# A change to a kernel

A Trainium2 kernel in raw Bass. Each change is traced through the code before it is run; then its result is given, and at the end why.

## The inputs

The reference program's inputs, by name, type and shape:

~~~text
x: float32 [50000, 64]
src: int32 [25000]
dst: int32 [25000]
edge_attr_64: float32 [25000, 64]
L0_gnn_eps: float32 [1]
L0_gnn_W1: float32 [64, 128]
L0_gnn_b1: float32 [128]
L0_gnn_gamma1: float32 [128]
L0_gnn_beta1: float32 [128]
L0_gnn_W2: float32 [128, 64]
L0_gnn_b2: float32 [64]
L0_gnn_gamma2: float32 [64]
L0_gnn_beta2: float32 [64]
L1_gnn_lin1_w: float32 [3, 64, 64]
L1_gnn_lin2_w: float32 [3, 64, 64]
L1_gnn_root_w: float32 [3, 64, 64]
L1_gnn_root_b: float32 [3, 64]
L1_gnn_final_w: float32 [64, 256]
L1_gnn_final_b: float32 [64]
~~~

## The kernel

This version passes the check below. Parts that the changes do not touch are left out, as marked.

~~~python
from contextlib import ExitStack
import concourse.bass as bass
from concourse import mybir
F32 = mybir.dt.float32
BF16 = mybir.dt.bfloat16
I32 = mybir.dt.int32
ALU = mybir.AluOpType
ACT = mybir.ActivationFunctionType
AX_X = mybir.AxisListType.X
P = 128
D = 64
N = 50000
E = 25000
C = 196
U = 14
J = 8
G = 49
# ... lines 18 to 21 left out
LAYERS = 3
# ... lines 23 to 28 left out
def wait_apart(eng, sem, value, passed):
    eng.wait_ge(sem, value)
    eng.sem_inc(passed, 1)
class Chain:
    def __init__(self, eng, sem):
        self.eng, self.sem, self.n = eng, sem, 0
    def add(self, ins):
# ... lines 36 to 38 left out
    def link(self, ins):
        self.add(ins)
        self.eng.wait_ge(self.sem, self.n)
class Scope:
    count = 0
    def __init__(self, nc, name):
        Scope.count += 1
        self.nc, self.name, self.ctx = nc, f"{name}{Scope.count}", ExitStack()
        self.sems = []
# ... lines 48 to 55 left out
    def sb(self, name, shape, dt=F32):
        return self.ctx.enter_context(self.nc.sbuf_tensor(f"{self.name}_{name}", shape, dt))
    def ps(self, name, shape, dt=F32):
        return self.ctx.enter_context(self.nc.psum_tensor(f"{self.name}_ps_{name}", shape, dt))
    def sem(self, name):
        self.sems.append(self.nc.alloc_semaphore(name=f"{self.name}_sem_{name}"))
        return self.sems[-1]
def sort_edges(nc, k, src, dst):
    vec, pe = nc.vector, nc.tensor
    with Scope(nc, "sort") as s:
# ... lines 66 to 107 left out
        ends = s.sb("ends", [P, 2, 2, C])
# ... lines 109 to 112 left out
        loaded = s.sem("loaded")
# ... lines 114 to 118 left out
        used = s.sem("used")
        counted = s.sem("counted")
# ... lines 121 to 137 left out
            def _(sp):
                sp.wait_ge(memset_done, 2)
                for ends_of, at in ((dst, key[0]), (src, key[1])):
                    sp.dma_start(at[0:127, :], ends_of[0:127 * C].rearrange("(p c) -> p c", c=C)).then_inc(loaded, 16)
                    sp.dma_start(at[127:128, 0:E - 127 * C], ends_of[127 * C:E].rearrange("(p c) -> p c", p=1)).then_inc(loaded, 16)
            @block.gpsimd
            def _(pool):
                nc.gpsimd.iota(iota_i[:, :], [[1, T]], base=0, channel_multiplier=0).then_inc(iota_done, 1)
                nc.gpsimd.iota(iotap_i[:, :], [[1, 1]], base=0, channel_multiplier=1).then_inc(iota_done, 1)
                nc.gpsimd.iota(edge_i[:, :], [[1, C]], base=0, channel_multiplier=C).then_inc(iota_done, 1)
# ... lines 148 to 347 left out
def by_group(eng, body, late=0):
# ... lines 349 to 355 left out
def past(g, n):
    return not isinstance(g, int) or g >= n
def back(stage, eng, g, s, lag):
    if not isinstance(g, int) or 0 <= g - lag < G:
        stage(eng, g - lag, (s - lag) % 4)
def uses(g, s):
    return (g - s % 2) * 8 + 16
def rows(table, g):
    v = table.rearrange("(g p f) d -> g p (f d)", p=P, f=J)
    return v[bass.ds(g, 1), :, :].rearrange("a p f -> (a p) f")
# ... lines 366 to 371 left out
class Norm:
    def __init__(self, nc, k, s, stored):
        self.nc, self.k, self.stored = nc, k, stored
# ... lines 375 to 378 left out
        self.mean = s.sb("mean", [P, 2, J])
# ... lines 380 to 389 left out
        self.h_done = s.sem("h_done")
# ... lines 391 to 405 left out
    def deviation(self, act, g, s):
        act.wait_ge(self.var_done, g + 1)
        self.nc.scalar.activation(self.std[:, s % 2, :], self.var[:, s % 2, :], ACT.Sqrt, bias=self.k.eps[:, 0:1], scale=1.0 / D).then_inc(self.std_done, 1)
    def scale(self, dve, g, s):
        dve.wait_ge(self.std_done, g + 1)
        self.nc.vector.reciprocal(self.rstd[:, s % 2, :], self.std[:, s % 2, :]).then_inc(self.rstd_done, 1)
        if past(g, 2):
            dve.wait_ge(self.stored[s % 2], uses(g, s) - 16)
        dve.wait_ge(self.rstd_done, g + 1)
        self.nc.vector.scalar_tensor_tensor(out=self.h[:, s % 2], in0=self.cent[:, s], scalar=0.0, in1=self.rstd[:, s % 2, :].unsqueeze(2).to_broadcast([P, J, D]), op0=ALU.max, op1=ALU.mult).then_inc(self.h_done, 1)
def tiles(ap):
    return ap.rearrange("p (j d) -> p j d", d=D)
def all_stored(eng, stored):
    eng.wait_ge(stored[0], (G + 1) // 2 * 16)
    eng.wait_ge(stored[1], G // 2 * 16)
def normalise_input(nc, k, x, table):
    with Scope(nc, "ln") as s:
# ... lines 423 to 428 stand in the diff
            def _(sp):
                def load(g, s):
                    if past(g, 2):
                        sp.wait_ge(nm.cent_done, g - 1)
                    sp.dma_start(xin[0:lanes(g), s % 2, :], outer_rows(nc, x, g)).then_inc(loaded[s % 2], 16)
                by_group(sp, load)
            @block.vector
            def _(dve):
                def add_up(dve, g, s):
                    dve.wait_ge(loaded[s % 2], uses(g, s))
                    nm.add_up(dve, g, s, tiles(xin[:, s % 2, :]))
                def group(g, s):
                    back(nm.scale, dve, g, s, 2)
                    back(add_up, dve, g, s, 0)
                    back(nm.variance, dve, g, s, 1)
                    back(lambda dve, g, s: nm.center(dve, g, s, tiles(xin[:, s % 2, :])), dve, g, s, 0)
                by_group(dve, group, 2)
            @block.scalar
            def _(act):
                def group(g, s):
                    back(nm.deviation, act, g, s, 1)
                    back(nm.square, act, g, s, 0)
                by_group(act, group, 1)
# ... lines 452 to 464 stand in the diff
        self.msg = s.sb("msg", [P, 2, B * D])
        self.oh = s.sb("oh_b", [P, 2, B, P])
        self.ps_r = s.ps("r", [P, 512])
        self.indexed = s.sem("indexed")
        self.indices_seen = s.sem("indices_seen")
        self.landed = [s.sem(f"landed{u}") for u in range(4)]
        self.taken = s.sem("taken")
        self.made = s.sem("made")
        self.staged = s.sem("staged")
        self.kept = s.sem("kept")
# ... lines 475 to 480 stand in the diff
            self.ps_m = s.ps("m", [P, 512])
            self.rows_kept = s.sem("rows_kept")
            self.rows_seen = s.sem("rows_seen")
        else:
            self.attr = s.sb("attr", [P, 4, B * D])
            self.numbers = s.sb("numbers", [P, 4, B], I32)
    def gather(self, pool, g, s):
# ... lines 488 to 492 left out
        nc.gpsimd.tensor_copy(self.idx[:, s, :], k.other[:, self.d, bass.ds(B * g, B)]).then_inc(self.indexed, 1)
        wait_apart(pool, self.indexed, g + 1, self.indices_seen)
        for q in range(B):
            nc.gpsimd.indirect_dma_start(out=self.land[:, s, q * D:(q + 1) * D], out_offset=None, in_=self.table, in_offset=bass.IndirectOffsetOnAxis(ap=self.idx[:, s, q:q + 1], axis=0)).then_inc(self.landed[s], 16)
            if self.edge_attr is not None:
                nc.gpsimd.indirect_dma_start(out=self.attr[:, s, q * D:(q + 1) * D], out_offset=None, in_=self.edge_attr, in_offset=bass.IndirectOffsetOnAxis(ap=self.numbers[:, s, q:q + 1], axis=0)).then_inc(self.landed[s], 16)
    def turn(self, t, g, s):
# ... lines 500 to 505 left out
    def keep_rows(self, act, g, s):
        act.wait_ge(self.taken, g + 1)
        if past(g, 2):
            act.wait_ge(self.made, g - 1)
        self.nc.scalar.copy(self.rows_t[:, s % 2, :], self.ps_t[0:D, :]).then_inc(self.rows_kept, 1)
    def transform(self, t, g, s):
        t.wait_ge(self.rows_kept, g + 1)
        if past(g, 1):
            t.wait_ge(self.kept, g)
        for q in range(B):
            last = self.nc.tensor.matmul(self.ps_m[:, q * D:(q + 1) * D], self.rows_t[:, s % 2, q * P:(q + 1) * P], self.weights, start=True, stop=True)
        last.then_inc(self.made, 1)
    def keep(self, act, g, s):
        act.wait_ge(self.made, g + 1)
# ... lines 520 to 526 stand in the diff
            dve.wait_ge(self.kept, g - 1)
            dve.wait_ge(self.summed, g - 1)
# ... lines 529 to 535 stand in the diff
        self.nc.vector.tensor_tensor(self.oh[:, s % 2], self.k.iota[:, 0:P].unsqueeze(1).to_broadcast([P, B, P]),
                                     self.k.pb[:, self.d, bass.ds(g * B, B)].unsqueeze(2).to_broadcast([P, B, P]), ALU.is_equal).then_inc(self.hot, 1)
    def sum_up(self, t, g, s):
        t.wait_ge(self.staged if self.edge_attr is None else self.taken, g + 1)
        t.wait_ge(self.hot, g + 1)
        if past(g, 1):
            t.wait_ge(self.sums_kept, g)
        for q in range(B):
            last = self.nc.tensor.matmul(self.ps_r[:, q * D:(q + 1) * D], self.oh[:, s % 2, q, :], self.msg[:, s % 2, q * D:(q + 1) * D], start=True, stop=True)
# ... lines 545 to 563 stand in the diff
    def one_hot(self, dve, g, s):
        if past(g, 2):
            dve.wait_ge(self.tiles_done, g - 1)
        self.nc.vector.tensor_tensor(self.oh[:, s % 2], self.k.iota[:, 0:P].unsqueeze(1).to_broadcast([P, J, P]),
                                     self.k.pa[:, self.d, bass.ds(g * J, J)].unsqueeze(2).to_broadcast([P, J, P]), ALU.is_equal).then_inc(self.hot, 1)
    def sum_tiles(self, t, g, s):
        k, nc = self.k, self.nc
        _, offs = nc.values_load_multi_w_load_instructions(
            k.offs[0:1, self.d, bass.ds(g * J, J), :].rearrange("p t w -> p (t w)"), engines=[mybir.EngineType.PE], min_val=0, max_val=C * D,
            skip_runtime_bounds_check_because="offsets come from ranks clamped to the tables")
        if past(g, 2):
            t.wait_ge(self.mean_done, g - 1)
# ... lines 576 to 611 stand in the diff
        with nc.Block() as block:
            @block.gpsimd
            def _(pool):
                by_group(pool, lambda g, s: ck.gather(pool, g, s))
            @block.tensor
            def _(t):
                by_group(t, lambda g, s: ck.sum_up(t, g, s))
            @block.scalar
            def _(act):
                def group(g, s):
                    ck.keep_added(act, g, s)
                    ck.keep_sums(act, g, s)
                by_group(act, group)
            @block.vector
            def _(dve):
                def group(g, s):
# ... lines 628 to 659 stand in the diff
                by_group(pool, lambda g, s: ck.gather(pool, g, s))
            @block.tensor
# ... lines 662 to 680 stand in the diff
            @block.vector
# ... lines 682 to 704 stand in the diff
    def turn(self, t, g, s, x):
        if past(g, 1):
            wait_apart(t, self.kept, 2 * g, self.passed)
        for j in range(J):
            last = self.nc.tensor.transpose(self.ps[j // 4][0:D, (j % 4) * P:(j % 4 + 1) * P], x[:, j * D:(j + 1) * D], self.k.ident[:, :])
            if j % 4 == 3:
                last.then_inc(self.turned, 1)
# ... lines 712 to 724 stand in the diff
        self.ps = [s.ps(f"w{i}", [P, 512]) for i in range(2)]
        self.h_loaded = [s.sem(f"h_loaded{i}") for i in range(2)]
        self.y_loaded = [s.sem(f"y_loaded{i}") for i in range(4)]
        self.y_stored = [s.sem(f"y_stored{i}") for i in range(4)]
        self.z_stored = [s.sem(f"z_stored{i}") for i in range(2)]
        self.product_done = s.sem("product_done")
        self.half_added = s.sem("half_added")
        self.seen = s.sem("root_seen")
    def load(self, sp, g, s):
        if past(g, 2):
            sp.wait_ge(self.tn.turned, 2 * g - 2)
        sp.dma_start(self.hin[:, s % 2, :], rows(self.h_tab, g)).then_inc(self.h_loaded[s % 2], 16)
        if past(g, 4):
            sp.wait_ge(self.y_stored[s], (g - s) * 4)
        sp.dma_start(self.y[:, s, :], rows(self.y_tab, g)).then_inc(self.y_loaded[s], 16)
    def turn(self, t, g, s):
# ... lines 741 to 748 stand in the diff
            t.wait_ge(self.tn.kept, 2 * g + h + 1)
# ... lines 750 to 756 stand in the diff
        if past(g, 2) and not self.ends:
            dve.wait_ge(self.z_stored[s % 2], uses(g, s) - 16)
        for h in range(2):
            dve.wait_ge(self.product_done, 2 * g + h + 1)
# ... lines 761 to 764 left out
            self.nc.vector.tensor_tensor(tiles(self.y[:, s, c]), v[:, :, 0:D], tiles(self.y[:, s, c]), ALU.add).then_inc(self.half_added, 1)
    def store(self, sp, g, s):
        sp.wait_ge(self.half_added, 2 * g + 2)
        if self.ends:
            sp.dma_start(outer_rows(self.nc, self.out, g), self.y[0:lanes(g), s, :]).then_inc(self.y_stored[s], 16)
        else:
            sp.dma_start(rows(self.y_tab, g), self.y[:, s, :]).then_inc(self.y_stored[s], 16)
            sp.dma_start(rows(self.z_tab, g), self.z[:, s % 2, :]).then_inc(self.z_stored[s % 2], 16)
    def end(self, sp):
        for s in range(4):
            sp.wait_ge(self.y_stored[s], ((G - 1 - s) // 4 + 1) * 16)
        if not self.ends:
            all_stored(sp, self.z_stored)
def last_product(nc, k, h_tab, y_tab, out):
    with Scope(nc, "last") as s:
        rt = Root(nc, k, s, LAYERS, h_tab, None, y_tab, out)
        with nc.Block() as block:
            @block.sync
            def _(sp):
                def group(g, s):
                    back(rt.load, sp, g, s, 0)
                    back(rt.store, sp, g, s, 2)
                by_group(sp, group, 2)
                rt.end(sp)
            @block.tensor
            def _(t):
                def group(g, s):
                    back(rt.turn, t, g, s, 0)
                    back(rt.product, t, g, s, 1)
                by_group(t, group, 1)
            @block.scalar
            def _(act):
                by_group(act, lambda g, s: rt.keep(act, g, s))
            @block.vector
            def _(dve):
# ... lines 800 to 813 stand in the diff
        rooted = s.sem("rooted")
        with nc.Block() as block:
            @block.sync
            def _(sp):
                def load(g, s):
                    if past(g, 2):
                        sp.wait_ge(mixed, g - 1)
                    sp.dma_start(hin[:, s % 2, :], rows(k.tab[0], g)).then_inc(loaded[s % 2], 16)
                by_group(sp, load)
            @block.tensor
            def _(t):
                def turn(t, g, s):
                    t.wait_ge(mixed, g + 1)
                    tn.turn(t, g, s, hp[:, s % 2, :])
                def product(t, g, s):
                    for h in range(2):
                        t.wait_ge(tn.kept, 2 * g + h + 1)
                        if past(g, 1):
                            t.wait_ge(counted, 2 * g + h - 1)
                        nc.tensor.matmul(ps_z[h][:, :], k.w1[:, :], tn.sb[:, s % 2, h * 512:(h + 1) * 512], start=True, stop=True).then_inc(made, 1)
                def group(g, s):
                    back(tl.sum_tiles, t, g, s, 0)
                    back(product, t, g, s, 2)
                    back(turn, t, g, s, 1)
                by_group(t, group, 2)
            @block.scalar
            def _(act):
                def store(g, s):
                    if past(g, 2):
                        act.wait_ge(stored[s % 2], uses(g, s) - 16)
                        act.wait_ge(made, 2 * g - 2)
                    tn.keep(act, g, s)
# ... lines 846 to 852 stand in the diff
                def mix(dve, g, s):
                    dve.wait_ge(loaded[s % 2], uses(g, s))
# ... lines 855 to 868 stand in the diff
        dve.wait_ge(made, 2 * g + h + 1)
        if last_group:
            for j in range(4):
                last = nc.vector.bn_stats(stats[0:parts, 2 * (G - 1) + h * 4 + j, :], ps[h][0:parts, j * P:j * P + LAST])
# ... lines 873 to 898 stand in the diff
        first_done = s.sem("first_done")
# ... lines 900 to 905 stand in the diff
        def at(g):
            return z_t[bass.ds(g, 1), :, :].rearrange("a f n -> (a f) n")
        with nc.Block() as block:
            @block.sync
            def _(sp):
                def load(g, s):
                    if past(g, 2):
                        sp.wait_ge(first_done, 2 * g - 2)
                    sp.dma_start(hp[:, s % 2, :], at(g)).then_inc(loaded[s % 2], 16)
                by_group(sp, load)
            @block.tensor
            def _(t):
                def early(t, g, s):
                    t.wait_ge(loaded[s % 2], uses(g, s))
# ... lines 920 to 923 left out
                def late(t, g, s):
                    for h in range(2):
                        t.wait_ge(relued, 2 * g + h + 1)
                        if past(g, 1):
                            t.wait_ge(copied, 2 * g + h - 1)
                        nc.tensor.matmul(ps_z[h][0:D, :], k.w2[:, :], a1[:, s % 2, h * 512:(h + 1) * 512], start=True, stop=True).then_inc(made, 1)
                def group(g, s):
                    back(early, t, g, s, 0)
                    back(late, t, g, s, 1)
                by_group(t, group, 1)
            @block.scalar
            def _(act):
                def group(g, s):
                    for h in range(2):
                        act.wait_ge(first_done, 2 * g + h + 1)
                        if past(g, 2):
# ... lines 940 to 960 stand in the diff
def finish_first(nc, k, x, z_t, y_tab, h_tab):
    with Scope(nc, "fin") as s:
        z = s.sb("z", [D, 2, J * P])
# ... lines 964 to 968 left out
        z_loaded = [s.sem(f"z_loaded{i}") for i in range(2)]
        x_loaded = [s.sem(f"x_loaded{i}") for i in range(2)]
        h_stored = [s.sem(f"h_stored{i}") for i in range(2)]
        y_stored = [s.sem(f"y_stored{i}") for i in range(2)]
        relued = s.sem("relued")
        back_done = s.sem("back_done")
# ... lines 975 to 980 stand in the diff
            def _(sp):
                def load(g, s):
                    if past(g, 2):
                        sp.wait_ge(relued, g - 1)
                    sp.dma_start(z[:, s % 2, :], z_t[bass.ds(g, 1), :, :].rearrange("a f n -> (a f) n")).then_inc(z_loaded[s % 2], 16)
                    if past(g, 2):
                        sp.wait_ge(added, g - 1)
# ... lines 988 to 990 left out
            def _(act):
                def relu(act, g, s):
                    act.wait_ge(z_loaded[s % 2], uses(g, s))
# ... lines 994 to 996 left out
                def group(g, s):
                    back(relu, act, g, s, 0)
                    back(nm.square, act, g, s, 1)
                    back(nm.deviation, act, g, s, 2)
                by_group(act, group, 2)
            @block.tensor
            def _(t):
                def group(g, s):
# ... lines 1005 to 1012 left out
            def _(dve):
                def add(dve, g, s):
                    dve.wait_ge(back_done, g + 1)
                    dve.wait_ge(x_loaded[s % 2], uses(g, s))
                    nc.vector.tensor_tensor(x1[:, s % 2, :], xin[:, s % 2, :], ps_b[s % 2][:, :], ALU.add).then_inc(added, 1)
                def normal(dve, g, s):
                    dve.wait_ge(added, g + 1)
                    nm.add_up(dve, g, s, tiles(x1[:, s % 2, :]))
                    if past(g, 2):
                        dve.wait_ge(y_stored[s % 2], uses(g, s) - 16)
                    nc.vector.tensor_tensor(tiles(y[:, s % 2, :]), tiles(x1[:, s % 2, :]), k.final_b[:, :].unsqueeze(1).to_broadcast([P, J, D]), ALU.add).then_inc(y_done, 1)
                    nm.center(dve, g, s, tiles(x1[:, s % 2, :]))
                def group(g, s):
                    back(add, dve, g, s, 0)
                    back(nm.variance, dve, g, s, 2)
                    back(normal, dve, g, s, 1)
                    back(nm.scale, dve, g, s, 3)
                by_group(dve, group, 3)
# ... lines 1031 to 1041 stand in the diff
                        store(g, s)
                    else:
                        back(store_h, pool, g, s, 2)
                by_group(pool, group, 2)
                all_stored(pool, h_stored)
                all_stored(pool, y_stored)
def load_parameters(nc, k, a):
    with Scope(nc, "par") as s:
        wn = s.sb("wn", [D, 13, D])
        ps = [s.ps(f"w{i}", [P, 512]) for i in range(2)]
        loaded = s.sem("loaded")
# ... lines 1053 to 1057 left out
        with nc.Block() as block:
            @block.sync
            def _(sp):
                def load(to, of):
                    n[0] += 1
                    sp.dma_start(to, of).then_inc(loaded, 16)
# ... lines 1064 to 1076 left out
            def _(t):
                t.wait_ge(loaded, 16 * 17)
                for i in range(13):
                    last = nc.tensor.transpose(ps[i // 8][0:D, (i % 8) * D:(i % 8 + 1) * D], wn[:, i, :], k.ident[0:D, 0:D])
                last.then_inc(turned, 1)
# ... lines 1082 to 1093 left out
class Kept:
    def __init__(self, s):
# ... lines 1096 to 1103 left out
        self.keep = s.sb("keep", [P, 2, C])
        self.offs = s.sb("offs", [1, 2, T, 2], I32)
        self.w1 = s.sb("w1", [D, 2 * D])
        self.w2 = s.sb("w2", [2 * D, D])
        self.wt = s.sb("wt", [D, 13, D])
        self.b1, self.gamma1, self.beta1, self.scale1, self.shift1 = (
            s.sb(name, [2 * D, 1]) for name in ("b1", "gamma1", "beta1", "scale1", "shift1"))
        self.b2, self.gamma2, self.beta2, self.scale2, self.shift2 = (
            s.sb(name, [D, 1]) for name in ("b2", "gamma2", "beta2", "scale2", "shift2"))
# ... lines 1113 to 1120 stand in the diff
            return self.wt[:, 6, :]
        return self.wt[:, 2 * layer:2 * layer + 2, :].rearrange("p a d -> p (a d)")
def build(nc, a, out):
    with Scope(nc, "kept") as s:
        k = Kept(s)
# ... lines 1126 to 1150 stand in the diff
def kernel(**inputs):
    import numpy as np
    import concourse.bacc as bacc
    from concourse.bass_utils import run_bass_kernel_spmd
# ... lines 1155 to 1163 left out
~~~

## The check

Each version is built for the chip and then run in the instruction-level simulator with its race detector on. The run must end, and the outputs must be finite and agree with the reference within bounds. A version can fail by a data race, a semaphore race, a deadlock, NaN or inf, wrong values, a read of memory that it has not written, or a refusal by the build. The simulator fills memory that was never written with NaN and refuses most reads of bytes that still belong to an earlier tile. The race detector takes semaphore waits and drains, with what follows from them, as order. Queue order serves between TensorE's matmuls and transposes, except in the row-tile case below; on another engine it does not order a compute instruction's write after an earlier compute instruction's read, whatever the distance. It also counts as data races, when nothing orders them, two engines on one PSUM bank and 32-partition quadrant, reads included; two matmuls from different row tiles of one tiling mode into one bank and quadrant; and two Pool instructions in which different Q7 cores both read or both write the same 16 partitions, the cores being counted from each operand's start partition. A wait on an engine's compute instruction covers its earlier compute instructions. Most reads of SBUF or PSUM bytes last written under another tensor's name are refused, padding included.

## Change 1, to the kernel above

~~~diff
--- before.py
+++ after.py
@@ -423,6 +423,7 @@
         xin = s.sb("xin", [P, 2, J * D])
         loaded = [s.sem(f"loaded{i}") for i in range(2)]
         stored = [s.sem(f"stored{i}") for i in range(2)]
+        store_seen = s.sem("store_seen")
         nm = Norm(nc, k, s, stored)
         with nc.Block() as block:
             @block.sync
@@ -452,13 +453,14 @@
             @block.gpsimd
             def _(pool):
                 def store(g, s):
-                    pool.wait_ge(nm.h_done, g + 1)
+                    wait_apart(pool, nm.h_done, g + 1, store_seen)
                     pool.dma_start(rows(table, g), nm.h[:, s % 2].rearrange("p j d -> p (j d)")).then_inc(stored[s % 2], 16)
                 by_group(pool, store)
                 all_stored(pool, stored)
 B = C // G
 class Chunks:
-    def __init__(self, nc, k, s, d, table, weights=None, edge_attr=None):
+    def __init__(self, nc, k, s, d, table, weights=None, edge_attr=None, spill=None):
+        self.spill = spill
         self.nc, self.k, self.d, self.table, self.weights, self.edge_attr = nc, k, d, table, weights, edge_attr
         self.land = s.sb("land", [P, 4, B * D])
         self.idx = s.sb("idx", [P, 4, B], I32)
@@ -475,6 +477,9 @@
         self.hot = s.sem("chunk_hot")
         self.summed = s.sem("summed")
         self.sums_kept = s.sem("sums_kept")
+        if spill is not None:
+            self.sums = s.sb("sums", [P, 2, B * D])
+            self.spilled = [s.sem(f"spilled{i}") for i in range(2)]
         if edge_attr is None:
             self.rows_t = s.sb("rows_t", [D, 2, B * P])
             self.ps_t = s.ps("t", [P, 512])
@@ -520,7 +525,7 @@
         if past(g, 2):
             act.wait_ge(self.summed, g - 1)
         self.nc.scalar.copy(self.msg[:, s % 2, :], self.ps_m[:, 0:B * D]).then_inc(self.staged, 1)
-        self.nc.scalar.copy(self.k.msg[:, bass.ds(g * (B * D), B * D)], self.ps_m[:, 0:B * D]).then_inc(self.kept, 1)
+        self.nc.scalar.copy(self.k.msg[self.d][:, bass.ds(g * (B * D), B * D)], self.ps_m[:, 0:B * D]).then_inc(self.kept, 1)
     def add_attr(self, dve, g, s):
         dve.wait_ge(self.landed[s], (g - s) * 8 * B + 32 * B)
         if past(g, 2):
@@ -529,7 +534,7 @@
         self.nc.vector.tensor_tensor(self.msg[:, s % 2, :], self.land[:, s, :], self.attr[:, s, :], ALU.add).then_inc(self.taken, 1)
     def keep_added(self, act, g, s):
         act.wait_ge(self.taken, g + 1)
-        self.nc.scalar.copy(self.k.msg[:, bass.ds(g * (B * D), B * D)], self.msg[:, s % 2, :]).then_inc(self.kept, 1)
+        self.nc.scalar.copy(self.k.msg[self.d][:, bass.ds(g * (B * D), B * D)], self.msg[:, s % 2, :]).then_inc(self.kept, 1)
     def one_hot(self, dve, g, s):
         if past(g, 2):
             dve.wait_ge(self.summed, g - 1)
@@ -545,19 +550,28 @@
         last.then_inc(self.summed, 1)
     def keep_sums(self, act, g, s):
         act.wait_ge(self.summed, g + 1)
-        self.nc.scalar.copy(self.k.carry[:, bass.ds(g * (B * D) + D, B * D)], self.ps_r[:, 0:B * D]).then_inc(self.sums_kept, 1)
-    def carry(self, dve):
-        dve.wait_ge(self.sums_kept, G)
-        self.nc.vector.memset(self.k.carry[:, 0:D], 0.0)
-        sums = self.k.carry[:, D:(C + 1) * D].rearrange("p (c f) -> p f c", f=D)
-        for f in range(D):
-            self.nc.vector.tensor_tensor_scan(sums[:, f, :], self.k.keep[:, self.d, :], sums[:, f, :], 0.0, ALU.mult, ALU.add)
+        if self.spill is not None:
+            if past(g, 2):
+                act.wait_ge(self.spilled[s % 2], uses(g, s) - 16)
+            to = self.sums[:, s % 2, :]
+        else:
+            to = self.k.carry[:, bass.ds(g * (B * D) + D, B * D)]
+        self.nc.scalar.copy(to, self.ps_r[:, 0:B * D]).then_inc(self.sums_kept, 1)
+    def spill_sums(self, sp, g, s):
+        sp.wait_ge(self.sums_kept, g + 1)
+        sp.dma_start(self.spill[:, bass.ds(g * (B * D), B * D)], self.sums[:, s % 2, :]).then_inc(self.spilled[s % 2], 16)
+def carry_over(nc, k, d):
+    nc.vector.memset(k.carry[:, 0:D], 0.0)
+    sums = k.carry[:, D:(C + 1) * D].rearrange("p (c f) -> p f c", f=D)
+    for f in range(D):
+        last = nc.vector.tensor_tensor_scan(sums[:, f, :], k.keep[:, d, :], sums[:, f, :], 0.0, ALU.mult, ALU.add)
+    return last
 class Tiles:
-    def __init__(self, nc, k, s, d):
-        self.nc, self.k, self.d = nc, k, d
+    def __init__(self, nc, k, s, d, used):
+        self.nc, self.k, self.d, self.used = nc, k, d, used
         self.oh = s.sb("oh", [P, 2, J, P])
         self.ps = [s.ps(f"agg{i}", [P, 512]) for i in range(2)]
-        self.agg = s.sb("agg", [P, 2, J * D])
+        self.agg = s.sb("agg", [P, J * D])
         self.hot = s.sem("hot")
         self.tiles_done = s.sem("tiles_done")
         self.mean_done = s.sem("tile_mean_done")
@@ -576,36 +590,41 @@
         t.wait_ge(self.hot, g + 1)
         for j in range(J):
             o = self.ps[s % 2][:, j * D:(j + 1) * D]
-            nc.tensor.matmul(o, self.oh[:, s % 2, j, :], k.msg[:, bass.ds(offs[2 * j], D)], start=True, stop=False)
+            nc.tensor.matmul(o, self.oh[:, s % 2, j, :], k.msg[self.d][:, bass.ds(offs[2 * j], D)], start=True, stop=False)
             last = nc.tensor.matmul(o, k.ident[:, :], k.carry[:, bass.ds(offs[2 * j + 1], D)], start=False, stop=True)
         last.then_inc(self.tiles_done, 1)
     def mean(self, dve, g, s):
+        if past(g, 1):
+            dve.wait_ge(self.used, g)
         dve.wait_ge(self.tiles_done, g + 1)
-        self.nc.vector.tensor_tensor(tiles(self.agg[:, s % 2, :]), tiles(self.ps[s % 2][:, :]),
+        self.nc.vector.tensor_tensor(tiles(self.agg[:, :]), tiles(self.ps[s % 2][:, :]),
                                      self.k.inv[:, self.d, bass.ds(g * J, J)].unsqueeze(2).to_broadcast([P, J, D]), ALU.mult).then_inc(self.mean_done, 1)
 class Combine:
     def __init__(self, nc, k, s, d, z, target, relu):
         self.nc, self.z, self.target, self.relu = nc, z, target, relu
-        self.tl = Tiles(nc, k, s, d)
-        self.zin = s.sb("zin", [P, 2, J * D])
-        self.loaded = [s.sem(f"z_loaded{i}") for i in range(2)]
-        self.stored = [s.sem(f"res_stored{i}") for i in range(2)]
         self.added = s.sem("added")
+        self.tl = Tiles(nc, k, s, d, used=self.added)
+        self.zin = s.sb("zin", [P, 4, J * D])
+        self.loaded = [s.sem(f"z_loaded{i}") for i in range(4)]
+        self.stored = [s.sem(f"res_stored{i}") for i in range(4)]
         self.relued = s.sem("relued")
     def load(self, sp, g, s):
-        if past(g, 2):
-            sp.wait_ge(self.stored[s % 2], uses(g, s) - 16)
-        sp.dma_start(self.zin[:, s % 2, :], rows(self.z, g)).then_inc(self.loaded[s % 2], 16)
+        if past(g, 4):
+            sp.wait_ge(self.stored[s], (g - s) * 4)
+        sp.dma_start(self.zin[:, s, :], rows(self.z, g)).then_inc(self.loaded[s], 16)
     def add(self, dve, g, s):
-        dve.wait_ge(self.loaded[s % 2], uses(g, s))
+        dve.wait_ge(self.loaded[s], (g - s) * 4 + 16)
         dve.wait_ge(self.tl.mean_done, g + 1)
-        self.nc.vector.tensor_tensor(self.zin[:, s % 2, :], self.tl.agg[:, s % 2, :], self.zin[:, s % 2, :], ALU.add).then_inc(self.added, 1)
+        self.nc.vector.tensor_tensor(self.zin[:, s, :], self.tl.agg[:, :], self.zin[:, s, :], ALU.add).then_inc(self.added, 1)
     def store(self, act, g, s):
         act.wait_ge(self.added, g + 1)
         if self.relu:
-            self.nc.scalar.activation(self.zin[:, s % 2, :], self.zin[:, s % 2, :], ACT.Relu).then_inc(self.relued, 1)
+            self.nc.scalar.activation(self.zin[:, s, :], self.zin[:, s, :], ACT.Relu).then_inc(self.relued, 1)
             act.wait_ge(self.relued, g + 1)
-        act.dma_start(rows(self.target, g), self.zin[:, s % 2, :]).then_inc(self.stored[s % 2], 16)
+        act.dma_start(rows(self.target, g), self.zin[:, s, :]).then_inc(self.stored[s], 16)
+    def end(self, act):
+        for s in range(4):
+            act.wait_ge(self.stored[s], ((G - 1 - s) // 4 + 1) * 16)
 def gather_edges_and_attributes(nc, k, table, edge_attr):
     with Scope(nc, "edges") as s:
         ck = Chunks(nc, k, s, 0, table, edge_attr=edge_attr)
@@ -628,32 +647,12 @@
                     ck.one_hot(dve, g, s)
                     ck.add_attr(dve, g, s)
                 by_group(dve, group)
-                ck.carry(dve)
-def combine(nc, k, d, z, target, relu):
-    with Scope(nc, "comb") as s:
-        cb = Combine(nc, k, s, d, z, target, relu)
-        with nc.Block() as block:
-            @block.sync
-            def _(sp):
-                by_group(sp, lambda g, s: cb.load(sp, g, s))
-            @block.tensor
-            def _(t):
-                by_group(t, lambda g, s: cb.tl.sum_tiles(t, g, s))
-            @block.vector
-            def _(dve):
-                def group(g, s):
-                    back(cb.tl.one_hot, dve, g, s, 0)
-                    back(cb.tl.mean, dve, g, s, 1)
-                    back(cb.add, dve, g, s, 1)
-                by_group(dve, group, 1)
-            @block.scalar
-            def _(act):
-                by_group(act, lambda g, s: cb.store(act, g, s))
-                all_stored(act, cb.stored)
-def gather_edges(nc, k, d, table, weights, root=None):
+                dve.wait_ge(ck.sums_kept, G)
+                carry_over(nc, k, ck.d)
+def gather_first(nc, k, layer, h_tab, z_tab, y_tab):
     with Scope(nc, "edges") as s:
-        ck = Chunks(nc, k, s, d, table, weights=weights)
-        rt = Root(nc, k, s, *root) if root else None
+        ck = Chunks(nc, k, s, 0, h_tab, weights=k.wt[:, 7 + layer, :])
+        rt = Root(nc, k, s, layer, h_tab, z_tab, y_tab)
         with nc.Block() as block:
             @block.gpsimd
             def _(pool):
@@ -662,19 +661,16 @@
             def _(t):
                 def group(g, s):
                     back(ck.turn, t, g, s, 0)
-                    if rt:
-                        back(rt.turn, t, g, s, 0)
+                    back(rt.turn, t, g, s, 0)
                     back(ck.transform, t, g, s, 1)
-                    if rt:
-                        back(rt.product, t, g, s, 0)
+                    back(rt.product, t, g, s, 0)
                     back(ck.sum_up, t, g, s, 2)
                 by_group(t, group, 2)
             @block.scalar
             def _(act):
                 def group(g, s):
                     back(ck.keep_rows, act, g, s, 0)
-                    if rt:
-                        back(rt.keep, act, g, s, 0)
+                    back(rt.keep, act, g, s, 0)
                     back(ck.keep, act, g, s, 1)
                     back(ck.keep_sums, act, g, s, 2)
                 by_group(act, group, 2)
@@ -682,23 +678,89 @@
             def _(dve):
                 def group(g, s):
                     back(ck.one_hot, dve, g, s, 0)
-                    if rt:
-                        back(rt.add, dve, g, s, 0)
+                    back(rt.add, dve, g, s, 0)
                 by_group(dve, group)
-                ck.carry(dve)
-            if rt:
-                @block.sync
-                def _(sp):
-                    def group(g, s):
-                        back(rt.load, sp, g, s, 0)
-                        back(rt.store, sp, g, s, 2)
-                    by_group(sp, group, 2)
-                    rt.end(sp)
+                dve.wait_ge(ck.sums_kept, G)
+                carry_over(nc, k, 0)
+            @block.sync
+            def _(sp):
+                def group(g, s):
+                    back(rt.load, sp, g, s, 0)
+                    back(rt.store, sp, g, s, 2)
+                by_group(sp, group, 2)
+                rt.end(sp)
+def gather_second(nc, k, layer, h_tab, z_tab, spill):
+    with Scope(nc, "both") as s:
+        ck = Chunks(nc, k, s, 1, h_tab, weights=k.wt[:, 10 + layer, :], spill=spill)
+        cb = Combine(nc, k, s, 0, z_tab, z_tab, relu=False)
+        with nc.Block() as block:
+            @block.gpsimd
+            def _(pool):
+                by_group(pool, lambda g, s: ck.gather(pool, g, s))
+            @block.tensor
+            def _(t):
+                def group(g, s):
+                    back(ck.turn, t, g, s, 0)
+                    back(cb.tl.sum_tiles, t, g, s, 0)
+                    back(ck.transform, t, g, s, 1)
+                    back(ck.sum_up, t, g, s, 2)
+                by_group(t, group, 2)
+            @block.scalar
+            def _(act):
+                def group(g, s):
+                    back(ck.keep_rows, act, g, s, 0)
+                    back(ck.keep, act, g, s, 1)
+                    back(ck.keep_sums, act, g, s, 2)
+                by_group(act, group, 2)
+            @block.vector
+            def _(dve):
+                def group(g, s):
+                    back(cb.tl.one_hot, dve, g, s, 0)
+                    back(cb.tl.mean, dve, g, s, 1)
+                    back(cb.add, dve, g, s, 1)
+                    back(ck.one_hot, dve, g, s, 0)
+                by_group(dve, group, 1)
+            @block.sync
+            def _(sp):
+                def group(g, s):
+                    back(cb.load, sp, g, s, 0)
+                    back(cb.store, sp, g, s, 2)
+                    back(ck.spill_sums, sp, g, s, 3)
+                by_group(sp, group, 3)
+                cb.end(sp)
+                all_stored(sp, ck.spilled)
+def finish_layer(nc, k, z_tab, target, spill):
+    with Scope(nc, "comb") as s:
+        cb = Combine(nc, k, s, 1, z_tab, target, relu=True)
+        fetched = s.sem("fetched")
+        carried = s.sem("carried")
+        with nc.Block() as block:
+            @block.sync
+            def _(sp):
+                sp.dma_start(k.carry[:, D:(C + 1) * D], spill[:, :]).then_inc(fetched, 16)
+                by_group(sp, lambda g, s: cb.load(sp, g, s))
+            @block.tensor
+            def _(t):
+                t.wait_ge(carried, 1)
+                by_group(t, lambda g, s: cb.tl.sum_tiles(t, g, s))
+            @block.vector
+            def _(dve):
+                def group(g, s):
+                    back(cb.tl.one_hot, dve, g, s, 0)
+                    back(cb.tl.mean, dve, g, s, 1)
+                    back(cb.add, dve, g, s, 1)
+                dve.wait_ge(fetched, 16)
+                carry_over(nc, k, 1).then_inc(carried, 1)
+                by_group(dve, group, 1)
+            @block.scalar
+            def _(act):
+                by_group(act, lambda g, s: cb.store(act, g, s))
+                cb.end(act)
 class Turn:
-    def __init__(self, nc, k, s, name="turn"):
-        self.nc, self.k = nc, k
+    def __init__(self, nc, k, s, slots=2, name="turn"):
+        self.nc, self.k, self.slots = nc, k, slots
         self.ps = [s.ps(f"{name}{i}", [P, 512]) for i in range(2)]
-        self.sb = s.sb(f"{name}_sb", [D, 2, J * P])
+        self.sb = s.sb(f"{name}_sb", [D, slots, J * P])
         self.turned = s.sem(f"{name}_turned")
         self.kept = s.sem(f"{name}_kept")
         self.passed = s.sem(f"{name}_passed")
@@ -712,13 +774,13 @@
     def keep(self, act, g, s):
         for h in range(2):
             act.wait_ge(self.turned, 2 * g + h + 1)
-            self.nc.scalar.copy(self.sb[:, s % 2, h * 512:(h + 1) * 512], self.ps[h][0:D, :]).then_inc(self.kept, 1)
+            self.nc.scalar.copy(self.sb[:, s % self.slots, h * 512:(h + 1) * 512], self.ps[h][0:D, :]).then_inc(self.kept, 1)
 class Root:
     def __init__(self, nc, k, s, layer, h_tab, z_tab, y_tab, out=None):
         self.nc, self.k, self.layer, self.h_tab, self.z_tab, self.y_tab, self.out = nc, k, layer, h_tab, z_tab, y_tab, out
         self.ends = layer == LAYERS
         self.W = D if self.ends else 2 * D
-        self.tn = Turn(nc, k, s)
+        self.tn = Turn(nc, k, s, slots=2 if self.ends else 1)
         self.hin = s.sb("hin", [P, 2, J * D])
         self.y = s.sb("y", [P, 4, J * D])
         self.z = s.sb("z", [P, 2, J * D])
@@ -741,8 +803,8 @@
         wait_apart(t, self.h_loaded[s % 2], uses(g, s), self.seen)
         self.tn.turn(t, g, s, self.hin[:, s % 2, :])
     def keep(self, act, g, s):
-        if past(g, 2):
-            act.wait_ge(self.product_done, 2 * g - 2)
+        if past(g, self.tn.slots):
+            act.wait_ge(self.product_done, 2 * (g - self.tn.slots) + 2)
         self.tn.keep(act, g, s)
     def product(self, t, g, s):
         for h in range(2):
@@ -750,7 +812,7 @@
             if past(g, 1):
                 t.wait_ge(self.half_added, 2 * g + h - 1)
             for j in range(4):
-                last = self.nc.tensor.matmul(self.ps[h][:, j * self.W:(j + 1) * self.W], self.tn.sb[:, s % 2, (4 * h + j) * P:(4 * h + j + 1) * P], self.k.wt_pair(self.layer), start=True, stop=True)
+                last = self.nc.tensor.matmul(self.ps[h][:, j * self.W:(j + 1) * self.W], self.tn.sb[:, s % self.tn.slots, (4 * h + j) * P:(4 * h + j + 1) * P], self.k.wt_pair(self.layer), start=True, stop=True)
             last.then_inc(self.product_done, 1)
     def add(self, dve, g, s):
         dve.wait_ge(self.y_loaded[s], (g - s) * 4 + 16)
@@ -800,14 +862,16 @@
                 by_group(dve, lambda g, s: rt.add(dve, g, s))
 def mix_nodes(nc, k, z_t):
     with Scope(nc, "mix") as s:
-        tl = Tiles(nc, k, s, 0)
+        mixed = s.sem("mixed")
+        tl = Tiles(nc, k, s, 0, used=mixed)
         tn = Turn(nc, k, s)
         hin = s.sb("hin", [P, 2, J * D])
         hp = s.sb("hp", [P, 2, J * D])
+        stats = s.sb("stats", [P, 2 * (G - 1) + 8, 6])
+        moments = s.sb("moments", [P, 4])
         ps_z = [s.ps(f"z{i}", [P, 512]) for i in range(2)]
         loaded = [s.sem(f"loaded{i}") for i in range(2)]
         stored = [s.sem(f"stored{i}") for i in range(2)]
-        mixed = s.sem("mixed")
         made = s.sem("made")
         counted = s.sem("counted")
         stats_done = s.sem("stats_done")
@@ -846,7 +910,7 @@
                     act.wait_ge(tn.kept, 2 * g + 2)
                     act.dma_start(z_t[bass.ds(g, 1), :, :].rearrange("a f n -> (a f) n"), tn.sb[:, s % 2, :]).then_inc(stored[s % 2], 16)
                 by_group(act, store)
-                root_of_variance(nc, act, k, stats_done, rooted, P)
+                root_of_variance(nc, act, k, moments, stats_done, rooted, P)
                 all_stored(act, stored)
             @block.vector
             def _(dve):
@@ -855,14 +919,14 @@
                     dve.wait_ge(tl.mean_done, g + 1)
                     if past(g, 2):
                         dve.wait_ge(tn.turned, 2 * g - 2)
-                    nc.vector.scalar_tensor_tensor(out=hp[:, s % 2, :], in0=hin[:, s % 2, :], scalar=k.one_eps[:, 0:1], in1=tl.agg[:, s % 2, :], op0=ALU.mult, op1=ALU.add).then_inc(mixed, 1)
+                    nc.vector.scalar_tensor_tensor(out=hp[:, s % 2, :], in0=hin[:, s % 2, :], scalar=k.one_eps[:, 0:1], in1=tl.agg[:, :], op0=ALU.mult, op1=ALU.add).then_inc(mixed, 1)
                 def group(g, s):
                     back(tl.one_hot, dve, g, s, 0)
                     back(tl.mean, dve, g, s, 1)
-                    back(lambda dve, g, s: statistics(nc, dve, g, ps_z, made, counted, k.stats, P), dve, g, s, 3)
+                    back(lambda dve, g, s: statistics(nc, dve, g, ps_z, made, counted, stats, P), dve, g, s, 3)
                     back(mix, dve, g, s, 1)
                 by_group(dve, group, 3)
-                aggregate(nc, dve, k, counted, stats_done, rooted, P, k.b1, k.gamma1, k.beta1, k.scale1, k.shift1)
+                aggregate(nc, dve, k, stats, moments, counted, stats_done, rooted, P, k.b1, k.gamma1, k.beta1, k.scale1, k.shift1)
 def statistics(nc, dve, g, ps, made, counted, stats, parts):
     last_group = isinstance(g, int) and g == G - 1
     for h in range(2):
@@ -873,26 +937,28 @@
         else:
             last = nc.vector.bn_stats(stats[0:parts, bass.ds(2 * g + h, 1), :].rearrange("p a b -> p (a b)"), ps[h][0:parts, :])
         last.then_inc(counted, 1)
-def aggregate(nc, dve, k, counted, done, rooted, parts, bias, gamma, beta, scale, shift):
-    m = k.moments[0:parts, :]
+def aggregate(nc, dve, k, stats, moments, counted, done, rooted, parts, bias, gamma, beta, scale, shift):
+    m = moments[0:parts, :]
     ch = Chain(dve, done)
     dve.wait_ge(counted, 2 * G)
-    ch.link(nc.vector.bn_aggr(m[:, 0:2], k.stats[0:parts, :, :].rearrange("p a b -> p (a b)")))
+    ch.link(nc.vector.bn_aggr(m[:, 0:2], stats[0:parts, :, :].rearrange("p a b -> p (a b)")))
     dve.wait_ge(rooted, 1)
     ch.link(nc.vector.reciprocal(m[:, 2:3], m[:, 2:3]))
     ch.link(nc.vector.tensor_tensor(scale[:, :], m[:, 2:3], gamma[:, :], ALU.mult))
     ch.link(nc.vector.tensor_tensor(m[:, 3:4], m[:, 0:1], bias[:, :], ALU.add))
     ch.link(nc.vector.tensor_tensor(m[:, 3:4], bias[:, :], m[:, 3:4], ALU.subtract))
     nc.vector.scalar_tensor_tensor(out=shift[:, :], in0=m[:, 3:4], scalar=scale[:, 0:1], in1=beta[:, :], op0=ALU.mult, op1=ALU.add).then_inc(done, 1)
-def root_of_variance(nc, act, k, done, rooted, parts):
+def root_of_variance(nc, act, k, moments, done, rooted, parts):
     act.wait_ge(done, 1)
-    nc.scalar.activation(k.moments[0:parts, 2:3], k.moments[0:parts, 1:2], ACT.Sqrt, bias=k.eps[0:parts, 0:1]).then_inc(rooted, 1)
+    nc.scalar.activation(moments[0:parts, 2:3], moments[0:parts, 1:2], ACT.Sqrt, bias=k.eps[0:parts, 0:1]).then_inc(rooted, 1)
 def second_product(nc, k, z_t):
     with Scope(nc, "prod") as s:
         hp = s.sb("hp", [D, 2, J * P])
         a1 = s.sb("a1", [P, 2, J * P])
         z2 = s.sb("z2", [D, 2, J * P])
         ps_a = [s.ps(f"a{i}", [P, 512]) for i in range(2)]
+        stats = s.sb("stats", [P, 2 * (G - 1) + 8, 6])
+        moments = s.sb("moments", [P, 4])
         ps_z = [s.ps(f"z{i}", [P, 512]) for i in range(2)]
         loaded = [s.sem(f"loaded{i}") for i in range(2)]
         stored = [s.sem(f"stored{i}") for i in range(2)]
@@ -900,6 +966,7 @@
         relued = s.sem("relued")
         made = s.sem("made")
         copied = s.sem("copied")
+        store_seen = s.sem("store_seen")
         counted = s.sem("counted")
         done = s.sem("done")
         rooted = s.sem("rooted")
@@ -940,21 +1007,21 @@
                             act.wait_ge(made, 2 * g + h - 3)
                         nc.scalar.activation(a1[:, s % 2, h * 512:(h + 1) * 512], ps_a[h][:, :], ACT.Relu, bias=k.shift1[:, 0:1], scale=k.scale1[:, 0:1]).then_inc(relued, 1)
                 by_group(act, group)
-                root_of_variance(nc, act, k, done, rooted, D)
+                root_of_variance(nc, act, k, moments, done, rooted, D)
             @block.vector
             def _(dve):
                 def group(g, s):
                     if past(g, 2):
                         dve.wait_ge(stored[s % 2], uses(g, s) - 16)
-                    statistics(nc, dve, g, ps_z, made, counted, k.stats, D)
+                    statistics(nc, dve, g, ps_z, made, counted, stats, D)
                     for h in range(2):
                         nc.vector.tensor_copy(z2[:, s % 2, h * 512:(h + 1) * 512], ps_z[h][0:D, :]).then_inc(copied, 1)
                 by_group(dve, group)
-                aggregate(nc, dve, k, counted, done, rooted, D, k.b2, k.gamma2, k.beta2, k.scale2, k.shift2)
+                aggregate(nc, dve, k, stats, moments, counted, done, rooted, D, k.b2, k.gamma2, k.beta2, k.scale2, k.shift2)
             @block.gpsimd
             def _(pool):
                 def store(g, s):
-                    pool.wait_ge(copied, 2 * g + 2)
+                    wait_apart(pool, copied, 2 * g + 2, store_seen)
                     pool.dma_start(at(g), z2[:, s % 2, :]).then_inc(stored[s % 2], 16)
                 by_group(pool, store)
                 all_stored(pool, stored)
@@ -975,6 +1042,7 @@
         passed = s.sem("passed")
         added = s.sem("added")
         y_done = s.sem("y_done")
+        store_seen = s.sem("store_seen")
         nm = Norm(nc, k, s, h_stored)
         with nc.Block() as block:
             @block.sync
@@ -1031,11 +1099,11 @@
             @block.gpsimd
             def _(pool):
                 def store(g, s):
-                    pool.wait_ge(y_done, g + 1)
+                    wait_apart(pool, y_done, g + 1, store_seen)
                     pool.dma_start(rows(y_tab, g), y[:, s % 2, :]).then_inc(y_stored[s % 2], 16)
                     back(store_h, pool, g, s, 2)
                 def store_h(pool, g, s):
-                    pool.wait_ge(nm.h_done, g + 1)
+                    wait_apart(pool, nm.h_done, g + 1, store_seen)
                     pool.dma_start(rows(h_tab, g), nm.h[:, s % 2].rearrange("p j d -> p (j d)")).then_inc(h_stored[s % 2], 16)
                 def group(g, s):
                     if not isinstance(g, int) or g < G:
@@ -1113,8 +1181,6 @@
         self.one_eps = s.sb("one_eps", [P, 1])
         self.final_b = s.sb("final_b", [P, D])
         self.root_b = s.sb("root_b", [P, LAYERS, D])
-        self.stats = s.sb("stats", [P, 2 * (G - 1) + 8, 6])
-        self.moments = s.sb("moments", [P, 4])
         self.eps = s.sb("eps", [P, 1])
     def wt_pair(self, layer):
         if layer == LAYERS:
@@ -1126,25 +1192,28 @@
         k.tab = [nc.dram_tensor(f"tab{i}", (NP, D), F32, kind="Internal").ap() for i in range(2)]
         z_tab = nc.dram_tensor("z_tab", (NP, D), F32, kind="Internal").ap()
         y_tab = nc.dram_tensor("y_tab", (NP, D), F32, kind="Internal").ap()
+        spill = nc.dram_tensor("spill", (P, C * D), F32, kind="Internal").ap()
         z_t = nc.dram_tensor("z_t", (G, D, J * P), F32, kind="Internal").ap()
         k.dbg = (z_tab, y_tab, z_t)
         sort_edges(nc, k, a["src"], a["dst"])
         load_parameters(nc, k, a)
         normalise_input(nc, k, a["x"], k.tab[0])
-        with Scope(nc, "msgs") as m:
-            k.msg = m.sb("msg", [P, (C + 1) * D])
+        with Scope(nc, "msg") as m:
+            k.msg = [m.sb("first", [P, (C + 1) * D])]
             k.carry = m.sb("carry", [P, (C + 1) * D])
             gather_edges_and_attributes(nc, k, k.tab[0], a["edge_attr_64"])
             mix_nodes(nc, k, z_t)
-            second_product(nc, k, z_t)
-            finish_first(nc, k, a["x"], z_t, y_tab, k.tab[1])
+        second_product(nc, k, z_t)
+        finish_first(nc, k, a["x"], z_t, y_tab, k.tab[1])
+        with Scope(nc, "msgs") as m:
+            k.msg = [m.sb(f"of{d}", [P, (C + 1) * D]) for d in range(2)]
+            k.carry = m.sb("carry", [P, (C + 1) * D])
             for l in range(LAYERS):
                 h_in, h_out = k.tab[(l + 1) % 2], k.tab[l % 2]
-                gather_edges(nc, k, 0, h_in, k.wt[:, 7 + l, :], root=(l, h_in, z_tab, y_tab))
-                combine(nc, k, 0, z_tab, z_tab, relu=False)
-                gather_edges(nc, k, 1, h_in, k.wt[:, 10 + l, :])
-                combine(nc, k, 1, z_tab, h_out, relu=True)
-            last_product(nc, k, k.tab[(LAYERS + 1) % 2], y_tab, out)
+                gather_first(nc, k, l, h_in, z_tab, y_tab)
+                gather_second(nc, k, l, h_in, z_tab, spill)
+                finish_layer(nc, k, z_tab, h_out, spill)
+        last_product(nc, k, k.tab[(LAYERS + 1) % 2], y_tab, out)
 _INS = ["x", "src", "dst", "edge_attr_64", "L0_gnn_eps", "L0_gnn_W1", "L0_gnn_b1", "L0_gnn_gamma1", "L0_gnn_beta1",
         "L0_gnn_W2", "L0_gnn_b2", "L0_gnn_gamma2", "L0_gnn_beta2", "L1_gnn_lin1_w", "L1_gnn_lin2_w", "L1_gnn_root_w",
         "L1_gnn_root_b", "L1_gnn_final_w", "L1_gnn_final_b"]
~~~

### Trace

1. Hunks in order.
- Norm, prod and fin stores: `pool.wait_ge` becomes `wait_apart` with a new semaphore `store_seen`.
- Chunks: optional `spill` adds `sums` [P,2,256] and `spilled[2]`; `k.msg` becomes a list indexed by `d`; `carry` becomes the free function `carry_over`.
- Tiles: `agg` drops to one slot, guarded by `used`. Combine: `zin` has four slots, `loaded`/`stored` four each, and an `end`.
- `gather_first` is the old gather with Root. `gather_second` runs direction-1 chunks with direction-0 Combine. `finish_layer` fetches `spill` into `carry`.
- Turn has `slots`; Root uses one for layers 0 to 2.
- `stats`/`moments` move from Kept into mix and prod.
- build: new DRAM `spill` and two msg scopes.

2. `store_seen`: nothing waits on it. In fin both Pool waits increment it, from Pool only. The DMA follows the wait on the same sequencer, and the thresholds `g + 1` and `2 * g + 2` are unchanged, so source ordering stands.

3. Is `sums` reused too early? `keep_sums` at g=0,1 writes slots 0,1 freely. At g=2 it waits `spilled[0]` for uses(2,2)-16 = 16, one store. At g=3 it waits `spilled[1]` for (3-1)*8 = 16. At g=48 (s=0) it waits 384 = 24 stores (0..46). The spill waits `sums_kept` at g+1. A later spill on the same semaphore needs a copy that has itself waited for the earlier spill, so no two are in flight on it. `all_stored(sp, ck.spilled)` waits 400 and 384, matching 25 and 24 stores.

4. Does one-slot `agg` race? `mean(g)` waits `used >= g`. In Combine that is `added` after add(g-1); in mix it is `mixed` after mix(g-1). DVE trip g+1 runs mean(g), then add(g) or mix(g), so each wait is met by an earlier instruction. RAW is covered by `mean_done, g + 1`. `self.added` and `mixed` are both created before Tiles receives them.

5. `zin`: load(4) on s=0 waits `stored[0] >= 16`; load(48) waits 192 = 12 stores. add(48) waits 208 = 13 loads. `end` for s=0 waits (48//4+1)*16 = 208; for s=1..3, 192. Load g+4 starts only after store g, which followed add's wait on load g, so increments of one semaphore are ordered. In `finish_layer` Relu works in place, `relued` is waited before the DMA, and the SP's wait covers the store.

6. Can `gather_second` deadlock? Trip g:
- PE: turn(g), sum_tiles(g), transform(g-1), sum_up(g-2).
- DVE: tl.one_hot(g), mean(g-1), add(g-1), ck.one_hot(g).
- ACT: keep_rows(g), keep(g-1), keep_sums(g-2).
- SP: load(g), store(g-2), spill(g-3).

sum_tiles(g) needs tl.one_hot(g), whose predecessor ck.one_hot(g-1) needs `summed >= g-2`, i.e. sum_up(g-3), PE trip g-1. sum_up(g-3) needs keep_sums(g-4) from ACT trip g-2, which needs spill(g-6), SP trip g-3. That trip needs store(g-5), so add(g-5), DVE trip g-4. Every edge points to an earlier trip or an earlier place. add(g-1) needs load(g-1), which needs store(g-5), issued in SP trip g-3. Of the stages listed, only one_hot, turn, sum_tiles, keep_rows and load run in the first trip, at g=0. The tails are late=1 for DVE (mean and add of 48), 2 for PE and ACT, and 3 for SP; each covers its largest lag. No cycle is found.

7. `cb.store` is given `sp` in place of `act`. With relu=False the scalar branch is skipped and only `act.dma_start` runs, legal on SP. ACT does no store there, so `stored` has one issuer.

8. PSUM: `gather_second` has r, t, m, agg0, agg1, five banks. `gather_first` has three plus turn0/1 and w0/1, seven. ACT reads r, t and m after `summed`, `taken` or `made`; DVE reads agg after `tiles_done`; sum_tiles(g) waits `mean_done, g - 1` before rewriting its bank. Each start=True matmul in agg is followed directly by its own start=False partner, so a later clear of the bank's bits, a hazard the Trainium skill describes under PSUM, breaks no open sum.

9. One-slot Turn: Root.keep(g) waits `product_done` >= 2*(g-1)+2 = 2g, all of product(g-1). On PE trip g, rt.turn(g) precedes rt.product(g); product(g) waits keep(g), which needs turn(g) and product(g-1). ACT in front of it has keep_rows(g), whose turn(g) comes earlier on PE, and keep_rows' `made >= g-1` is transform(g-2), trip g-1. transform(g-1) needs `kept >= g-1`, ACT trip g-1. No cycle. For `last_product`, slots=2 gives 2*(g-2)+2 = 2g-2, the old value. The mix Turn keeps its default of two.

10. Who writes each new name before its first read?
- `msg[d]`: `keep` writes columns 0..12543 (49*256) before the consuming block. Column C stays unwritten. Would offsets reach it? The old msg was also written only to 12543, and a read of its last 64 columns would have been refused there too; the same offs are used, so the passing run shows that they stop short.
- `carry` in the new scope: keep_sums writes from D up, memset writes 0:D, and the scans follow `sums_kept, G`. In `finish_layer` the fetch writes D up, DVE waits `fetched, 16`, and PE waits `carried, 1`, on the last scan, covering the earlier ones.
- `spill`: 49 stores cover all 12544 columns, awaited at the end.
- `stats`: rows 0..95 by 2g+h, and 96..103 by the last group, total 104. second_product writes and reads only the first 64 partitions. Moments columns 0..3 are each written before use.

11. Cross-direction hazards: while sum_tiles of direction 0 reads `msg[0]` and `carry`, direction 1 writes only `msg[1]` and `sums`. z_tab rows are loaded, added to and stored back in load → add → store order; `rt.end` and `cb.end` close their blocks. h_in is not written in these blocks; h_out is the other table.

12. Names and signatures: `aggregate` and `root_of_variance` receive stats and moments in the defined order. In scope "both", `oh_b`/`oh` and `chunk_hot`/`hot` differ. The spill fetch has rows of 50176 bytes over 128 partitions, far from the descriptor limit.

13. Space: msg twice plus carry = 3*50432 = 151296 bytes. gather_first: 4096+64+2048+4096+4096 for Chunks, then 4096+4096+8192+4096 for Root = 34880. gather_second: 14400+2048+8192+2048+8192 = 34880. Together 186176. The Trainium skill puts about 208 KiB in use, leaving about 26,700 for Kept. Printed Kept members: 1568+6272+512+256+3328+256+768 plus small ones, about 13100. Eight lines of Kept are left out. The used shapes suggest pa and inv (3136 each), other and pb (1568 each), ident 512, iota, and perhaps edge numbers, about 12300. The sum is near 25.4 KB, inside but close. It cannot be closed exactly. Moving out 2496 bytes of stats and cutting agg and Turn to one slot points to this budget.

14. Weighing: no ordering fault, unmatched count or unwritten read was found. The only open place is SBUF room in the two big scopes, where the unprinted members decide. The riskiest new access is the scan over the fetched `carry`, closed by `dve.wait_ge(fetched, 16)` and, for PE, `t.wait_ge(carried, 1)`. The forecast is a pass, with a refusal for space as the main alternative.

Verdict before the run: it passes the check (chance of passing: 80 in 100).

### Result

The version passed the check.

## Why change 1 passed

A near version failed with a data race:

~~~text
RaceCondition: Single-core race (core 0)
WRITE(mix7_agg) without proper synchronization with prior op READ(mix7_agg) which is DVE instruction #3330, but this WRITE is only synchronized with DVE instructions through #3329.
[cut]
~~~

From that version to this one:

~~~diff
--- before.py
+++ after.py
@@ -568,6 +568,6 @@
     return last
 class Tiles:
-    def __init__(self, nc, k, s, d):
-        self.nc, self.k, self.d = nc, k, d
+    def __init__(self, nc, k, s, d, used):
+        self.nc, self.k, self.d, self.used = nc, k, d, used
         self.oh = s.sb("oh", [P, 2, J, P])
         self.ps = [s.ps(f"agg{i}", [P, 512]) for i in range(2)]
@@ -595,4 +595,6 @@
         last.then_inc(self.tiles_done, 1)
     def mean(self, dve, g, s):
+        if past(g, 1):
+            dve.wait_ge(self.used, g)
         dve.wait_ge(self.tiles_done, g + 1)
         self.nc.vector.tensor_tensor(tiles(self.agg[:, :]), tiles(self.ps[s % 2][:, :]),
@@ -601,9 +603,9 @@
     def __init__(self, nc, k, s, d, z, target, relu):
         self.nc, self.z, self.target, self.relu = nc, z, target, relu
-        self.tl = Tiles(nc, k, s, d)
+        self.added = s.sem("added")
+        self.tl = Tiles(nc, k, s, d, used=self.added)
         self.zin = s.sb("zin", [P, 4, J * D])
         self.loaded = [s.sem(f"z_loaded{i}") for i in range(4)]
         self.stored = [s.sem(f"res_stored{i}") for i in range(4)]
-        self.added = s.sem("added")
         self.relued = s.sem("relued")
     def load(self, sp, g, s):
@@ -714,8 +716,8 @@
             def _(dve):
                 def group(g, s):
-                    back(ck.one_hot, dve, g, s, 0)
                     back(cb.tl.one_hot, dve, g, s, 0)
                     back(cb.tl.mean, dve, g, s, 1)
                     back(cb.add, dve, g, s, 1)
+                    back(ck.one_hot, dve, g, s, 0)
                 by_group(dve, group, 1)
             @block.sync
@@ -861,5 +863,6 @@
 def mix_nodes(nc, k, z_t):
     with Scope(nc, "mix") as s:
-        tl = Tiles(nc, k, s, 0)
+        mixed = s.sem("mixed")
+        tl = Tiles(nc, k, s, 0, used=mixed)
         tn = Turn(nc, k, s)
         hin = s.sb("hin", [P, 2, J * D])
@@ -870,5 +873,4 @@
         loaded = [s.sem(f"loaded{i}") for i in range(2)]
         stored = [s.sem(f"stored{i}") for i in range(2)]
-        mixed = s.sem("mixed")
         made = s.sem("made")
         counted = s.sem("counted")
~~~

The reduction of `agg` to one slot is the weakest place. On VectorE, `mean(g)` rewrites all of `agg`, which `mix(g-1)`, or `add(g-1)` in Combine, read in the trip before. The line that keeps it right is `dve.wait_ge(self.used, g)`, where `used` is `mixed` or `added`, each incremented by the reader itself.

The near version had one slot but no such wait. Its `mean` waited only for `tiles_done, g + 1`. That count shows `one_hot(g)` finished, through `hot`, but `one_hot(g)` stands before `mix(g-1)` in the DVE trip, so nothing covered the read. The message names a WRITE of `mix7_agg` after a READ by DVE instruction #3330, with order only through #3329. Likely #3330 is a `mix`, and #3329 an instruction before it, such as the `mean` whose `mean_done` that `mix` waits for.

The deciding rule is the checker's, shown by the message: queue order on VectorE does not order a write after an earlier read. The Trainium skill measures stale same-engine reads after writes, and states nothing for this direction, so harm on a chip is not run and unclear.

Combine's `add` had the same gap in the near version; no run shows a report there (not run).

The diff also moves `back(ck.one_hot, dve, g, s, 0)` to the end of the DVE trip in `gather_second`. That move has no part in the race reported in `mix_nodes`. By the printed waits the old place would have hung (not run): `ck.one_hot(2)` waits for `sum_up(0)`, which stands on PE behind `sum_tiles(2)`, and `sum_tiles(2)` waits for `tl.one_hot(2)`, which stood on DVE behind `ck.one_hot(2)`.

The trace in hindsight. Step 4 decided it: it put the one-slot `agg` in question and closed it with `used >= g`, met by `added` or `mixed`.



Step 10 rested partly on left-out lines: that column C of `msg` "stays unwritten" cannot be seen, since part of `gather` is not printed. Step 13 rested on a guess for the unprinted Kept members; its printed sums, 34880 for each scope and 186176 in all, recount correctly. The pass settles the room in SBUF and shows that no unwritten byte of `msg` is read. Step 14 named the fetched `carry` as riskiest, while the near version broke at `agg`.

To carry over. When a buffer loses its second slot and its writer and reader share VectorE, check that the writer waits, directly or through another engine's count that follows from such a wait, on a semaphore incremented by the previous reader or by a later VectorE compute instruction, or stands behind an explicit drain. A count reached through an instruction issued before that reader does not cover it.
